# A change to a kernel

A Trainium2 kernel in raw Bass for eight cores. Each change is traced through the code before it is run; then its result is given, and at the end why.

## The inputs

The reference program's inputs, by name, type and shape, before any split over the cores:

~~~text
L0_attn_a_x: float32 [8, 512, 128]
L0_attn_a_qkv_w: float32 [384, 128]
L0_attn_a_qkv_b: float32 [384]
L0_attn_a_proj_w: float32 [128, 128]
L0_attn_a_proj_b: float32 [128]
L0_attn_b_Wq: float32 [16, 128, 64]
L0_attn_b_Wk: float32 [16, 128, 64]
L0_attn_b_Wv: float32 [16, 128, 64]
L0_attn_b_Wo: float32 [16, 64, 128]
L0_attn_b_bq: float32 [16, 64]
L0_attn_b_bk: float32 [16, 64]
L0_attn_b_bv: float32 [16, 64]
L0_attn_b_bo: float32 [128]
L0_ffn_ln_gamma: float32 [128]
L0_ffn_ln_beta: float32 [128]
L0_ffn_fc1_q: int32 [128, 512]
L0_ffn_fc1_scales: float32 [1, 512]
L0_ffn_fc1_bias: float32 [512]
L0_ffn_fc2_q: int32 [512, 128]
L0_ffn_fc2_scales: float32 [4, 128]
L0_ffn_fc2_bias: float32 [128]
~~~

## The kernel

This version passes the check below. Parts that the changes do not touch are left out, as marked.

~~~python
from contextlib import ExitStack
import numpy as np
import concourse.bass as bass
from concourse import mybir
F32 = mybir.dt.float32
F32R = mybir.dt.float32r
BF16 = mybir.dt.bfloat16
I32 = mybir.dt.int32
ALU = mybir.AluOpType
ACT = mybir.ActivationFunctionType
AX = mybir.AxisListType
CORES = 8
P = 128
D = 128
B, N = 8, 512
TT = N // P
EPS = 1e-5
HA, DA = 16, 8
HL = HA // CORES
# ... lines 20 to 23 left out
TOK = P // DA
UNITS = NG * GP * TT
AHEAD = 20
HB, DB = 16, 64
NP = HB // 2
FF = 512
FT = FF // P
FU = 2
NU = N // FU
TU = TT // FU
SCALE_A = float(DA) ** -0.5
SCALE_B = float(DB) ** -0.5
MASKED = -1e30
R = range(2)
FIRST = {"wqk": 64, "wv": 32, "bqk": 1, "bv": 1, "mask_q": 1, "mask_k": 1, "ones_k": 1, "sel_out": 36,
         "ident": P, "sel_q": P, "sel_k": P, "rot": N}
LATER = {"wp": P, "gb": 2, "b1": FT, "bq": HB, "bk": HB, "bv": NP}
# ... lines 41 to 45 left out
def wait(eng, sem, v):
    if v > 0:
        eng.wait_ge(sem, v)
def tiles_of(c):
    return slice(c, TT, FU)
class FeedForward:
    def __init__(self, nc, ctx, spent, banks, out_banks):
        self.banks, self.out_banks = banks, out_banks
        sb = lambda n, s, t: [ctx.enter_context(nc.sbuf_tensor(f"f_{n}{c}", s, t)) for c in range(FU)]
# ... lines 55 to 67 left out
        cut = lambda start, n: [spent[:, start + c * n:start + (c + 1) * n] for c in range(FU)]
        self.HT = cut(0, NU)
        self.XN3 = [x.rearrange("p (t n) -> p t n", t=TU) for x in cut(FU * NU, NU)]
        self.Y = [x.rearrange("p (f n) -> p f n", f=FT) for x in cut(HB * DB, FT * NU)]
        sem = lambda n: ctx.enter_context(nc.semaphore(f"f_{n}"))
# ... lines 73 to 99 left out
        self.x_biased = sem("x_biased")
    def count(self, layer, c, of=1, k=None):
        return (layer * FU + c) * of + (of if k is None else k)
def program(nc, d, out):
    with ExitStack() as ctx:
        sb = lambda n, s, t: ctx.enter_context(nc.sbuf_tensor(n, s, t))
        sem = lambda n: ctx.enter_context(nc.semaphore(n))
# ... lines 107 to 111 left out
        later = lambda n: C2[:, columns(LATER, n)]
# ... lines 113 to 117 left out
        RAW = sb("b_raw", [P, HB * DB + NP * 2 * P], F32)
        WV = RAW[:, 0:HB * DB]
        WQK = RAW[:, HB * DB:].rearrange("p (j q n) -> p j q n", j=NP, q=2)
# ... lines 121 to 125 left out
        WVH = sb("b_wv_hi", [P, HB * DB], F32R)
        WVL = sb("b_wv_lo", [P, HB * DB], F32R)
# ... lines 128 to 134 left out
        XA = sb("x_all", [P, B, TT, P], F32)
# ... lines 136 to 149 left out
        NMW = [sb(f"a_neg_max{r}", [P, TT, P], F32) for r in R]
# ... lines 151 to 153 left out
        OX = sb("a_o_rows", [ROWS, GP, TOK, DA], F32)
        OCT = sb("a_o_cols", [P, N], F32)
        MH = DB
        XTH = sb("b_xt_hi", [P, N], F32R)
        XTL = sb("b_xt_lo", [P, N], F32R)
        Q1 = [sb(f"b_q1_{r}", [P, 2, N], F32R) for r in R]
        K1 = [sb(f"b_k1_{r}", [P, 2, N], F32R) for r in R]
        Q2 = [sb(f"b_q2_{r}", [P, 2, N], F32R) for r in R]
        K2 = [sb(f"b_k2_{r}", [P, 2, N], F32R) for r in R]
# ... lines 163 to 167 left out
        RDC = [sb(f"b_recip_den{r}", [P, P], F32) for r in R]
# ... lines 169 to 174 left out
        KS = [K1[g // 2][:, g % 2, :] for g in range(NG)]
# ... lines 176 to 179 left out
        PA = [PR[h][:, 0:2, :] for h in R]
        PB = [PR[h][:, 2, :] for h in R]
        DS = [PR[h][:, 3, 0:N - P] for h in R]
        Z = [PR[2][:, r, :] for r in R]
        RD = [PR[2][:, 2 + r, :] for r in R]
# ... lines 185 to 188 left out
        pV = [bank[4], bank[4], bank[7], bank[7]]
        pSel = [(bank[7], bank[5]), (bank[3], bank[2]), (bank[7], bank[7]), (bank[7], bank[7])]
        SET = [0, 1, 0, 0]
        BEFORE = [-1, -1, 0, 2]
        bM, bA, bB, bZ, bO, bT = bank[0:2], bank[2:4], bank[4], bank[5], bank[6], bank[7]
        first_in = sem("first_in")
        tables_in = sem("tables_in")
        wide_in = sem("wide_in")
        later_in = sem("later_in")
        ffn_w_in = sem("ffn_w_in")
        b_w_in = sem("b_w_in")
        arrived = [sem(f"xa_in{k}") for k in range(NG + 1)]
        xa_in = [arrived[k] for k in (0, 1, 2, 2, 3, 3, 4, 4)]
        x_in = sem("x_in")
        pool_set = sem("pool_set")
        v_set = sem("v_set")
        nm_set = sem("nm_set")
        w_step = sem("w_step")
        ffn_ready = sem("ffn_ready")
        wv_ready = sem("wv_ready")
        bias_wide = sem("bias_wide")
        bias_sum = sem("bias_sum")
        bias_total = sem("bias_total")
        x_biased = sem("x_biased")
        masks_set = sem("masks_set")
        wqk_ready = sem("wqk_ready")
        a_stats_done = sem("a_stats_done")
        a_mv_done = sem("a_mv_done")
        a_var_done = sem("a_var_done")
        a_neg_done = sem("a_neg_done")
        a_rstd_done = sem("a_rstd_done")
        xn_ready = sem("a_xn_ready")
        xn_by_pool = sem("a_xn_by_pool")
        xt_turned = sem("a_xt_turned")
        xt_copied = sem("a_xt_copied")
        qk_done = sem("a_qk_done")
        v_done = sem("a_v_done")
        rot_done = sem("a_rot_done")
        v_ready = sem("a_v_ready")
        vt_copied = sem("a_vt_copied")
        v_turned = sem("a_v_turned")
        hi_done = sem("a_hi_done")
        lo_done = sem("a_lo_done")
        sel_copied = sem("a_sel_copied")
        sel_done = sem("a_sel_done")
        less_done = sem("a_less_done")
        stacked = sem("a_stacked")
        pairs_set = sem("a_pairs_set")
        pairs_in = sem("a_pairs_in")
        pair_copied = sem("a_pair_copied")
        max_filled = sem("a_max_filled")
        max_reduced = sem("a_max_reduced")
        max_turned = sem("a_max_turned")
        max_added = sem("a_max_added")
        s_filled = sem("a_s_filled")
        exp_done = sem("a_exp_done")
        pv_done = sem("a_pv_done")
        ot_copied = sem("a_ot_copied")
        o_turned = sem("a_o_turned")
        o_recip = sem("a_o_recip")
        o_done = sem("a_o_done")
        oc_turned = sem("a_oc_turned")
        oc_copied = sem("a_oc_copied")
        q_mm = sem("b_q_mm")
# ... lines 253 to 258 stand in the diff
        sm_filled = sem("b_sm_filled")
        sm_reduced = sem("b_sm_reduced")
        nm_turned = sem("b_nm_turned")
        max_in = sem("b_max_in")
        st_filled = sem("b_st_filled")
        b_exp = sem("b_exp")
        probs_masked = sem("b_probs_masked")
        den_step = sem("b_den_step")
        b_pv = sem("b_pv")
        den_done = sem("b_den")
        den_spread = sem("b_den_spread")
        z_copied = sem("b_z_copied")
        rd_copied = [sem(f"b_rd_copied{r}") for r in R]
        recip_done = sem("b_recip")
        z_done = sem("b_z")
        wo_done = sem("b_wo")
        x_added = sem("b_x_added")
        stored = sem("stored")
# ... lines 277 to 284 stand in the diff
        STEPS = {
            "turn_x0": {2: -12, 3: 8}, "turn_x1": {2: -7, 3: 11},
            "project": {1: -19, 2: -6, 3: 13},
            "rotate": {1: -19, 2: -6, 3: 12},
            "project_v": {0: -18, 1: -11, 2: -4, 3: 14},
            "turn_v": {0: -13, 1: -8, 2: -2, 3: 15},
            "values": {0: -13, 1: -6, 2: -2, 3: 14},
            "select_q": {1: -16, 2: 0, 3: 17}, "select_k": {1: -12, 2: 4, 3: 20},
        }
        LAST_STATISTICS = -AHEAD
        LATE_BATCHES = 3
        LAST_STEP = UNITS + 9
        POOL_FROM = 3
        FILL = {UNITS + 3: 6, UNITS + 5: 10, UNITS + 7: 6}
        FFN_STEP = 41
        def unit_at(k, stage):
            return next((u for u, step in STEPS[stage].items() if step == k), None)
        def at_step(k, offset):
            g, rest = divmod(k - offset, GP * TT)
            return g if rest == 0 and 0 <= g < NG else None
        def score_bank(n):
            return pS[n % 2] if n < UNITS - GP * TT else (*pS, *pM[0:2])[n % 4]
        def max_bank(i, part):
            return (*bM, bT if i == 0 else bZ)[part]
        def projected_b(i, qk):
            return bA[qk] if i == 0 else bO if (i, qk) == (1, 0) else bM[qk]
        @block.sync
        def _(sp):
            def load_batches(b, n):
                src = d["x_all"][b:b + n].rearrange("b (p t) d -> p b (t d)", t=TT)
                dst = XA[:, b:b + n].rearrange("p b t d -> p b (t d)")
                sp.dma_start(dst, src).then_inc(xa_in[b], 16)
            def copy_pairs(g):
                sp.wait_ge(stacked, 2 * g + 2)
                if g < 3:
                    sp.wait_ge(pairs_set, g + 1)
                else:
                    sp.wait_ge(s_filled, GP * TT)
                for p in range(GP) if g else (2, 3):
                    rows = slice(32 * p, 32 * p + 32)
                    sp.dma_start(KP[g][p][rows].bitcast(F32), KS[g][rows].bitcast(F32)).then_inc(pairs_in, 16)
            def copy_high(i):
                sp.wait_ge(b_hi, hi_count(i, 0, 1))
                sp.dma_start(Q2[i % 2][0:DB].bitcast(F32), Q1[i % 2][0:DB].bitcast(F32)).then_inc(copied[i % 2], 16)
            def spread_recip(i):
                r = i % 2
                sp.wait_ge(recip_done, i + 1)
                wait(sp, z_done, i - 1)
                for h in R:
                    for t in range(TT):
                        row = 32 * t + 16 * h
                        sp.dma_start(RD[r][h * DB:(h + 1) * DB, t * P:(t + 1) * P],
                                     RDC[r][row:row + 1, :].unsqueeze(1).broadcast_to([1, DB, P])).then_inc(rd_copied[r], 16)
            split = columns(FIRST, "sel_q").start
            load_batches(0, 1)
            sp.dma_start(C1[:, 0:split], d["first"][:, 0:split]).then_inc(first_in, 16)
            load_batches(1, 1)
            sp.dma_start(C1[:, split:], d["first"][:, split:]).then_inc(tables_in, 16)
            load_batches(2, 2)
            load_batches(4, 2)
            sp.dma_start(CW[:], d["wide"].partition_broadcast(P)).then_inc(wide_in, 16)
            load_batches(6, 2)
            sp.dma_start(X[:], d["x_own"].rearrange("(t p) d -> p t d", p=P)).then_inc(x_in, 16)
            sp.dma_start(C2[:], d["later"]).then_inc(later_in, 16)
            sp.dma_start(Q1W[:], d["fc1_q"]).then_inc(ffn_w_in, 16)
# ... lines 350 to 360 left out
            for c in range(FU):
# ... lines 362 to 364 left out
            sp.wait_ge(stored, 16 * FU)
        @block.gpsimd
        def _(pool):
# ... lines 368 to 420 left out
                pool.wait_ge(s_filled, 3 * GP * TT)
                nc.gpsimd.tensor_tensor(WL[:, j:j + 2], WQK[:, j:j + 2], WH[:, j:j + 2].bitcast(F32), ALU.subtract)\
                    .then_inc(wqk_ready, 1)
            def spread_bias():
                pool.wait_ge(later_in, 16)
                for j in range(NP):
                    last = nc.gpsimd.tensor_copy(BVW[:, j, :], later("bv")[:, j:j + 1].broadcast_to([P, P]))
                last.then_inc(bias_wide, 1)
            def bias_x():
                pool.wait_ge(x_in, 16)
                pool.wait_ge(wide_in, 16)
                nc.gpsimd.tensor_tensor(X[:], X[:], wide("bp").unsqueeze(1).broadcast_to([P, TT, P]), ALU.add)\
                    .then_inc(x_biased, 1)
            def masks():
                nc.gpsimd.memset(MQ[:], MASKED).then_inc(masks_set, 1)
                nc.gpsimd.memset(SPREAD[:], 1.0).then_inc(masks_set, 1)
                nc.gpsimd.memset(GATHER[:], 0.0).then_inc(masks_set, 1)
                nc.gpsimd.memset(EYE[:], 1.0).then_inc(masks_set, 1)
                pool.wait_ge(masks_set, 4)
                nc.gpsimd.affine_select(out=MQ[:], in_=MQ[:], compare_op=ALU.is_gt, fill=0.0, base=0,
                                        pattern=[[0, 2], [1, P]], channel_multiplier=-1).then_inc(masks_set, 1)
                nc.gpsimd.affine_select(out=EYE[:], in_=EYE[:], compare_op=ALU.is_equal, fill=0.0, base=0,
                                        pattern=[[-1, P]], channel_multiplier=1).then_inc(masks_set, 1)
                nc.gpsimd.affine_select(out=SPREAD[:].rearrange("p t (h c) -> p t h c", h=2),
                                        in_=SPREAD[:].rearrange("p t (h c) -> p t h c", h=2),
                                        compare_op=ALU.is_equal, fill=0.0, base=0,
                                        pattern=[[-32, TT], [-16, 2], [0, DB]], channel_multiplier=1)\
                    .then_inc(masks_set, 1)
                nc.gpsimd.memset(GATHER[:, 0, 0:16], 1.0).then_inc(masks_set, 1)
                nc.gpsimd.memset(GATHER[:, 1, 16:32], 1.0).then_inc(masks_set, 1)
            def roots(layer, c):
                pool.wait_ge(F.var_done, F.count(layer, c))
                for k in (1, 0):
                    nc.gpsimd.tensor_tensor(F.rstd[c][:, k, :], F.var[c][:, k, :], MINUS_HALF[:, 0:TU], ALU.pow)\
                        .then_inc(F.rstd_done, 1)
            def residual(layer, c):
                pool.wait_ge(F.xn_ready, F.count(layer, c))
                nc.gpsimd.tensor_tensor(F.XR[c][:], F.XN[c][:], B2H[:].unsqueeze(1).broadcast_to([P, TU, P]), ALU.add)\
                    .then_inc(F.xs_ready, 1)
                pool.wait_ge(F.xs_ready, F.count(layer, c))
                nc.gpsimd.tensor_tensor(F.XR[c][:], F.XR[c][:], X[:, tiles_of(c), :], ALU.add).then_inc(F.xr_ready, 1)
            def root3(layer, c):
                pool.wait_ge(F.var3_done, F.count(layer, c))
                nc.gpsimd.tensor_tensor(F.rstd3[c][:], F.ve3[c][:], MINUS_HALF[:, 0:TU], ALU.pow)\
                    .then_inc(F.rstd3_done, 1)
            def bias_out(layer, c):
                pool.wait_ge(F.xn3_ready, F.count(layer, c))
                pool.wait_ge(bias_total, 1)
                nc.gpsimd.tensor_tensor(X[:, tiles_of(c), :], X[:, tiles_of(c), :],
                                        BOV[:].unsqueeze(1).broadcast_to([P, TU, P]), ALU.add).then_inc(F.x_biased, 1)
            def mask_probs(i, h, part):
                pool.wait_ge(b_exp, i * 4 + h * 2 + part + 1)
                blocks = PA[h][:, :, 0:P] if part == 0 else \
                    PB[h].rearrange("p (a n) -> p a n", n=P)[:, 0:TT:TT - 1, :]
                nc.gpsimd.affine_select(out=blocks, in_=blocks, compare_op=ALU.is_ge, fill=0.0, base=0,
                                        pattern=[[0, 2], [1, P]], channel_multiplier=-1).then_inc(probs_masked, 1)
            def den_first(i, h):
                pool.wait_ge(probs_masked, i * 4 + h * 2 + 1)
                wait(pool, den_done, i)
                nc.gpsimd.tensor_tensor(DS[h][:], PA[h][:, 0, P:N], PA[h][:, 1, 0:N - P], ALU.add).then_inc(den_step, 1)
            def den_rest(i, h):
                pool.wait_ge(probs_masked, i * 4 + h * 2 + 2)
                for k in range(2):
                    pool.wait_ge(den_step, i * 6 + h * 3 + k + 1)
# ... lines 485 to 490 stand in the diff
                nc.gpsimd.memset(NMW[r][:], 0.0).then_inc(nm_set, 1)
            pairs_zero(0)
            for g in range(NG):
                nc.gpsimd.memset(VS[g][:], 0.0).then_inc(v_set, 1)
            pool.wait_ge(v_set, NG)
            for g in range(NG):
                nc.gpsimd.memset(VS[g][:, :, :, DA:DA + 1], 1.0).then_inc(v_set, 1)
            pool.wait_ge(pool_set, 2)
            for b in range(BPG):
                root(b)
            pool.wait_ge(xn_ready, BPG)
            pairs_zero(1)
            for b in range(BPG, 2 * BPG):
                root(b)
            norm(1, range(1, BPG))
            root(2 * BPG)
            root(2 * BPG + 1)
            norm(2)
            bias_x()
            for b in range(3 * BPG, B):
                root(b)
            pairs_zero(2)
            norm(3)
            ffn_weights()
            value_weights()
            for j in range(0, NP, 2):
                query_weights_hi(j)
            spread_bias()
            masks()
            roots(0, 0)
            residual(0, 0)
            for j in range(0, NP, 2):
                query_weights_lo(j)
            roots(0, 1)
            residual(0, 1)
# ... lines 526 to 538 stand in the diff
            for c in range(FU):
                roots(1, c)
            for c in range(FU):
                residual(1, c)
        @block.tensor
        def _(pe):
            def turn_x(u, bl):
                if (b := u * BPG + bl) < POOL_FROM:
                    pe.wait_ge(xn_ready, b + 1)
                else:
                    pe.wait_ge(xn_by_pool, b - POOL_FROM + 1)
                if u == 1 or u > 1 and bl == 1:
                    pe.wait_ge(xt_copied, bl + 1 if u == 1 else u * BPG + 1)
                elif u > 1:
                    pe.wait_ge(stacked, 2 * u if u == 3 else 1)
                for t in range(TT):
                    last = nc.tensor.transpose(pT[u][bl][:, t * P:(t + 1) * P], XN[SET[u]][:, bl, t, :], IDENT)
                last.then_inc(xt_turned, 1)
            def project(u):
                pe.wait_ge(xt_copied, BPG * (u + 1))
                for rot in range(2):
                    for bl in range(BPG):
                        k = (rot * BPG + bl) * 32
                        last = nc.tensor.matmul(pQK[u][k:k + 32, :], first("wqk")[:, rot * 32:(rot + 1) * 32],
                                                XT[SET[u]][:, bl, :], start=True, stop=True)
                last.then_inc(qk_done, 1)
            def project_v(u):
                pe.wait_ge(rot_done, u + 1)
                if u == 1:
                    pe.wait_ge(v_ready, 1)
                for bl in range(BPG):
                    last = nc.tensor.matmul(pV[u][32 * bl:32 * bl + 32, :], first("wv"), XT[SET[u]][:, bl, :],
                                            start=True, stop=True)
                last.then_inc(v_done, 1)
            def turn_v(u):
                pe.wait_ge(vt_copied, u + 1)
                w = BPG * 32
                for t in range(TT):
                    last = nc.tensor.transpose(pV[u][:, t * w:(t + 1) * w], VT[:, t * P:(t + 1) * P], IDENT[0:w, 0:w])
                last.then_inc(v_turned, 1)
            def select(u, qk):
                pe.wait_ge(hi_done, u + 1)
                pe.wait_ge(lo_done, u + 1)
                pe.wait_ge(sel_copied, 1)
                if u > 1 and qk == 0:
                    pe.wait_ge(v_ready, u + 1)
                elif u > 1:
                    pe.wait_ge(stacked, 2 * u + 1)
                rows = SEL[:, qk * P:(qk + 1) * P]
                for part in range(2):
                    last = nc.tensor.matmul(pSel[u][qk][:], rows, PARTS[SET[u]][part],
                                            start=(part == 0), stop=(part == 1))
                last.then_inc(sel_done, 1)
            def max_unit(n):
                g, p, qt = n // (GP * TT), n // TT % GP, n % TT
                wait(pe, max_reduced, n - 2)
                tokens = slice(qt * P, (qt + 1) * P)
                if n < 2 * TT:
                    pe.wait_ge(pair_copied, p + 1)
                else:
                    pe.wait_ge(pairs_in, 16 * (GP * (g + 1) - 2))
                nc.tensor.matmul(pM[n % 3][:], QS[g][:, tokens], KP[g][p], start=True, stop=True).then_inc(max_filled, 1)
            def keep_busy(n, to):
                pe.wait_ge(sel_copied, 1)
                for _ in range(n):
# ... lines 604 to 608 left out
            def turn_max(g):
                pe.wait_ge(max_reduced, (g + 1) * GP * TT)
                wait(pe, max_added, g)
                wait(pe, oc_copied, g - 1)
# ... lines 613 to 615 left out
            def score_unit(n):
# ... lines 617 to 620 left out
                if n < UNITS - GP * TT + 2:
                    wait(pe, exp_done, n - 1)
# ... lines 623 to 629 left out
            def pv(g, kt):
                pe.wait_ge(exp_done, (g * TT + kt + 1) * GP)
                if kt == 0:
                    pe.wait_ge(v_ready, max(g + 1, 2))
                    wait(pe, ot_copied, g)
# ... lines 635 to 638 left out
            def turn_out(g, half):
                if half == 0:
                    pe.wait_ge(ot_copied, g + 1)
                    pe.wait_ge(max_added, min(g + 2, NG))
                    wait(pe, oc_copied, g)
                for j in range(half * TOK // 2, (half + 1) * TOK // 2):
# ... lines 645 to 657 left out
            def project_out(c):
                a, _ = F.banks[c]
                pe.wait_ge(oc_copied, NG // FU * (c + 1))
# ... lines 661 to 665 left out
                for k in range(TU):
                    t = c + k * FU
                    last = nc.tensor.matmul(a[:, k * P:(k + 1) * P], OCT[:, t * P:(t + 1) * P], later("wp"),
# ... lines 669 to 678 left out
            def fc1_tiles(c, part):
                return [(slice((2 * part + k) * P, (2 * part + k + 1) * P), F.banks[c][part][:, k * NU:(k + 1) * NU])
                        for k in range(2)]
            def fc1_hi(layer, c, part):
                pe.wait_ge(F.ht_copied, F.count(layer, c, 2, 1 + part))
                pe.wait_ge(ffn_ready, 3)
                for k, (w, to) in enumerate(fc1_tiles(c, part)):
                    nc.tensor.matmul(to, W1H[:, w], F.HTH[c][:], start=(k == 0), stop=False, skip_group_check=True)
                    nc.tensor.matmul(to, W1L[:, w], F.HTH[c][:], start=False, stop=False, skip_group_check=True)
            def fc1_lo(layer, c, part):
                pe.wait_ge(F.ht_lo, F.count(layer, c))
                for w, to in fc1_tiles(c, part):
                    nc.tensor.matmul(to, W1H[:, w], F.HTL[c][:], start=False, stop=True, skip_group_check=True)\
                        .then_inc(F.fc1_done, 1)
            def fc2(layer, c):
                to = F.out_banks[c]
                for t in range(FT):
                    pe.wait_ge(F.silu_done, F.count(layer, c, FT, t + 1))
                    for k in range(TU):
                        last = nc.tensor.matmul(to[:, k * P:(k + 1) * P], F.Y[c][:, t, k * P:(k + 1) * P], W2[:, t, :],
                                                start=(t == 0 and k == 0), stop=(t == FT - 1), skip_group_check=True)
                last.then_inc(F.fc2_done, 1)
            def turn_xt(layer, c):
                _, b = F.banks[c]
                pe.wait_ge(F.xn3_ready, F.count(layer, c))
                for k in range(TU):
                    last = nc.tensor.transpose(b[:, k * P:(k + 1) * P], F.XN3[c][:, k, :], IDENT)
                last.then_inc(F.xt_turned, 1)
            def values(layer, c, k):
                t = c + k * FU
                pe.wait_ge(F.xt_hi, F.count(layer, c))
                pe.wait_ge(wv_ready, 1)
                xt = slice(t * P, (t + 1) * P)
                for half in range(2):
                    to = v_banks[c][k][half][:]
                    w = slice(half * N, (half + 1) * N)
                    if k > 0:
                        pe.wait_ge(F.v_copied, F.count(layer, c, 2 * TU, 2 * k + half - 1))
                    if (c, k, half) == (1, 1, 1):
                        pe.wait_ge(b_lo, 6)
                    nc.tensor.matmul(to, XTH[:, xt], WVH[:, w], start=True, stop=False)
                    nc.tensor.matmul(to, XTH[:, xt], WVL[:, w], start=False, stop=False)
                    if half == 0:
                        pe.wait_ge(F.xt_lo, F.count(layer, c))
                    nc.tensor.matmul(to, XTL[:, xt], WVH[:, w], start=False, stop=True).then_inc(F.v_mm, 1)
            def sum_bias(j):
                pe.wait_ge(bias_wide, 1)
                pe.wait_ge(b_w_in, 48)
                pe.wait_ge(stacked, 2 * NG)
                nc.tensor.matmul(bank[7][:, 0:P], BVW[:, j, :], WO[:, j, :], start=(j == 0), stop=(j == NP - 1))\
                    .then_inc(bias_sum, 1)
            def project_b(i, qk):
                if qk == 0:
                    pe.wait_ge(wqk_ready, i // 2 + 1)
                if (i, qk) == (1, 0):
                    pe.wait_ge(F.v_copied, 2 * TU)
                else:
                    wait(pe, sm_reduced, 6 * i - 2 + qk)
                to = projected_b(i, qk)[:]
                nc.tensor.matmul(to, WH[:, i, qk, :], XTH[:], start=True, stop=False)
                nc.tensor.matmul(to, WL[:, i, qk, :], XTH[:], start=False, stop=False)
                pe.wait_ge(F.xt_lo, F.count(0, 1))
                nc.tensor.matmul(to, WH[:, i, qk, :], XTL[:], start=False, stop=True)\
                    .then_inc((q_mm, k_mm)[qk], 1)
# ... lines 743 to 752 stand in the diff
                if h == 0 and part == 2:
                    if i < 2:
                        pe.wait_ge(F.v_copied, F.count(0, i, 2 * TU, 2 * TU - 1))
                    wait(pe, z_copied, i - 1)
                elif h == 1:
                    pe.wait_ge(sm_reduced, i * 6 + part + 1)
                to = max_bank(i, part)
                for qt, keys in ((0, to[:, 0:256]), (1, to[:, 256:512])) if part == 0 else \
                        ((part + 1, to[:, 0:(part + 2) * P]),):
                    nc.tensor.matmul(keys, Q1[r][:, h, qt * P:(qt + 1) * P], K1[r][:, h, 0:max(256, (qt + 1) * P)],
                                     start=(part > 0 or qt == 0), stop=False, skip_group_check=True)
                if part == 0:
                    both = to[:].rearrange("p (a n) -> p a n", n=P)[:, 0:TT:TT - 1, :]
                    last = nc.tensor.matmul(both, EYE[:], MQ[:], start=False, stop=True, skip_group_check=True)
                else:
                    last = nc.tensor.matmul(keys[:, qt * P:(qt + 1) * P], EYE[:], MQ[:, 0, :], start=False, stop=True,
                                            skip_group_check=True)
                last.then_inc(sm_filled, 1)
            def turn_max_b(i):
                pe.wait_ge(sm_reduced, i * 6 + 6)
                if i == 0:
                    pe.wait_ge(F.v_copied, 2 * TU)
                wait(pe, recip_done, i - 1)
                for qt in range(TT):
                    last = nc.tensor.transpose(bT[:, qt * P:(qt + 1) * P], NM[i % 2][:, qt, :], IDENT)
                last.then_inc(nm_turned, 1)
            def scores_b(i, h, part):
                r = i % 2
                if h == 0 and part == 0:
                    pe.wait_ge(b_lo, i * 4 + 4)
                    pe.wait_ge(copied[r], (i // 2 + 1) * 16)
                    pe.wait_ge(max_in, i + 1)
                wait(pe, b_exp, i * 4 + h * 2 + part - 1)
                if (i, h, part) == (0, 0, 1):
                    pe.wait_ge(F.v_copied, 2 * TU + 2)
                for kt in (2 * part, 2 * part + 1):
                    q0 = min(kt * P, 256)
                    n = N - q0
                    to = bA[kt][:, 0:n] if part == 0 else bB[:, (kt - 2) * 256:(kt - 2) * 256 + n]
                    keys = slice(kt * P, (kt + 1) * P)
                    nc.tensor.matmul(to, K1[r][:, h, keys], Q1[r][:, h, q0:N], start=(kt < 3), stop=False,
                                     skip_group_check=True)
                    last = nc.tensor.matmul(to, K2[r][:, h, keys], Q2[r][:, h, q0:N], start=False, stop=True,
                                            skip_group_check=True)
                last.then_inc(st_filled, 1)
            def pv_b(i, kt):
                pe.wait_ge(probs_masked, i * 4 + (3 if kt < 2 else 4))
                if kt == 0:
                    wait(pe, z_copied, i)
                for h in R:
                    probs = PA[h][:, kt, 0:N - kt * P] if kt < 2 else \
                        PB[h][:, (kt - 2) * 256 + (kt - 2) * P:(kt - 1) * 256]
                    v = VB[:, kt, (2 * i + h) * DB:(2 * i + h + 1) * DB]
                    last = nc.tensor.matmul(bZ[h * DB:(h + 1) * DB, kt * P:N], v, probs,
                                            start=(kt == 0), stop=(kt == TT - 1), skip_group_check=True)
                last.then_inc(b_pv, 1)
            def denominators(i):
                pe.wait_ge(max_in, min(i + 2, NP))
                wait(pe, recip_done, i)
                if i == NP - 1:
                    pe.wait_ge(z_done, i)
                for h in R:
                    pe.wait_ge(den_step, i * 6 + h * 3 + 3)
                    for t in range(TT):
# ... lines 817 to 845 left out
            for k in range(-AHEAD, LAST_STEP):
# ... lines 847 to 870 left out
                for half in range(2):
                    if (g := at_step(k, 20 + half)) is not None:
                        turn_out(g, half)
# ... lines 874 to 964 left out
            for c in range(FU):
                fc2(1, c)
        @block.scalar
        def _(act):
            def copy_xt(u, bl):
                act.wait_ge(xt_turned, u * BPG + bl + 1)
                wait(act, qk_done, BEFORE[u] + 1)
                wait(act, v_done, BEFORE[u] + 1)
                nc.scalar.activation(XT[SET[u]][:, bl, :], pT[u][bl][:], ACT.Copy).then_inc(xt_copied, 1)
            def copy_vt(u):
                act.wait_ge(v_done, u + 1)
                wait(act, v_turned, u)
                nc.scalar.activation(VT[:], pV[u][0:BPG * 32, :], ACT.Identity, bias=first("bv")[0:BPG * 32])\
                    .then_inc(vt_copied, 1)
            def high(u):
                act.wait_ge(rot_done, u + 1)
                wait(act, sel_done, 2 * (BEFORE[u] + 1))
                nc.scalar.activation(PARTS[SET[u]][0], ROT[SET[u]], ACT.Copy).then_inc(hi_done, 1)
            def less(u, qk):
                act.wait_ge(sel_done, 2 * u + qk + 1)
                wait(act, stacked, 2 * u if qk == 0 else 2 * u + 1)
                bias = first("ones_k") if qk else 0.0
                nc.scalar.activation(LESS[SET[u]].bitcast(F32R), pSel[u][qk][:], ACT.Identity,
                                     scale=first(("mask_q", "mask_k")[qk]), bias=bias).then_inc(less_done, 1)
            def copy_pair(p):
                act.wait_ge(stacked, 2)
                act.wait_ge(pairs_set, 1)
                rows = slice(32 * p, 32 * p + 32)
                nc.scalar.activation(KP[0][p][rows], KS[0][rows].bitcast(F32), ACT.Copy).then_inc(pair_copied, 1)
            def exp_unit(n):
                g, kt, p = n // (GP * TT), n // GP % TT, n % GP
                act.wait_ge(s_filled, n + 1)
                wait(act, pv_done, (g - 1) * TT + kt + 1)
                nc.scalar.activation(PR[kt][:, p, :], score_bank(n)[:], ACT.Exp, scale=SCALE_A).then_inc(exp_done, 1)
            def copy_out(g):
                act.wait_ge(pv_done, (g + 1) * TT)
                wait(act, o_turned, 2 * g)
                nc.scalar.activation(OT[:], pO[:], ACT.Copy).then_inc(ot_copied, 1)
            def copy_rows(g):
                act.wait_ge(oc_turned, g + 1)
                w = BPG * ROWS
                dst = OCT[:].rearrange("p (h n) -> p h n", h=HL)[:, :, g * w:(g + 1) * w]
                nc.scalar.activation(dst, pX[:, 0:HL * w].rearrange("p (h n) -> p h n", h=HL), ACT.Copy)\
                    .then_inc(oc_copied, 1)
            def copy_ht(layer, c):
                _, b = F.banks[c]
                act.wait_ge(F.ht_turned, F.count(layer, c))
                act.wait_ge(later_in, 16)
                act.wait_ge(wv_ready, 1)
                g, s = later("gb")[:, 0:1], later("gb")[:, 1:2]
                nc.scalar.activation(F.HTH[c][:], b[:, 0:NU], ACT.Identity, scale=g, bias=s).then_inc(F.ht_copied, 1)
                nc.scalar.activation(F.HT[c][:], b[:, 0:NU], ACT.Identity, scale=g, bias=s).then_inc(F.ht_copied, 1)
            def silu(layer, c, t):
                act.wait_ge(F.fc1_done, F.count(layer, c, FT, t // 2 * 2 + 2))
                act.wait_ge(wqk_ready, 2 * c + 2)
                src = F.banks[c][t // 2][:, t % 2 * NU:(t % 2 + 1) * NU]
                nc.scalar.activation(F.Y[c][:, t, :], src, ACT.Silu, bias=later("b1")[:, t:t + 1])\
                    .then_inc(F.silu_done, 1)
            def xt_columns(c, tensor):
                return tensor[:].rearrange("p (t n) -> p t n", t=TT)[:, tiles_of(c), :]
            def turn_hi(layer, c):
                _, b = F.banks[c]
                act.wait_ge(F.xt_turned, F.count(layer, c))
                nc.scalar.activation(xt_columns(c, XTH), b[:, 0:NU].rearrange("p (t n) -> p t n", t=TU), ACT.Copy)\
                    .then_inc(F.xt_hi, 1)
            def copy_v(layer, c, k):
                for half in range(2):
                    act.wait_ge(F.v_mm, F.count(layer, c, 2 * TU, 2 * k + half + 1))
                    nc.scalar.activation(VB[:, c + k * FU, half * N:(half + 1) * N], v_banks[c][k][half][:], ACT.Copy)\
                        .then_inc(F.v_copied, 1)
            def high_b(i, qk, heads=R):
                r = i % 2
                dst, bias = ((Q1, "bq"), (K1, "bk"))[qk]
# ... lines 1038 to 1047 stand in the diff
                wait(act, st_filled, 4 * (i - 1))
                both = bT[0:2, :].rearrange("p (o n) -> p o n", o=1).to_broadcast([2, 2, N])
                nc.scalar.activation(Q2[i % 2][MH:MH + 2], both, ACT.Copy).then_inc(max_in, 1)
            def exp_b(i, h, part):
                act.wait_ge(st_filled, i * 4 + h * 2 + part + 1)
                if part == 0:
                    wait(act, b_pv, 4 * i)
                    wait(act, den_done, i)
                    for kt in range(2):
                        n = N - kt * P
                        last = nc.scalar.activation(PA[h][:, kt, 0:n], bA[kt][:, 0:n], ACT.Exp, scale=SCALE_B)
                    last.then_inc(b_exp, 1)
                else:
                    nc.scalar.activation(PB[h][:], bB[:], ACT.Exp, scale=SCALE_B).then_inc(b_exp, 1)
            def copy_z(i):
                act.wait_ge(b_pv, TT * (i + 1))
                wait(act, wo_done, i - 1)
                nc.scalar.activation(Z[i % 2], bZ[:], ACT.Copy).then_inc(z_copied, 1)
            def load_table(function):
                act.wait_ge(pool_set, 2)
                nc.scalar.activation(UNUSED[:], MINUS_HALF[:, 0:1], function)
            copy_xt(0, 0)
            copy_xt(0, 1)
            act.wait_ge(tables_in, 16)
            start = columns(FIRST, "sel_q").start
            nc.scalar.activation(SEL[:], C1[:, start:start + 2 * P], ACT.Copy).then_inc(sel_copied, 1)
            high(0)
            less(0, 0)
            less(0, 1)
            copy_xt(1, 0)
            copy_pair(0)
            copy_pair(1)
            copy_xt(1, 1)
            load_table(ACT.Exp)
            for k in range(-AHEAD, LAST_STEP):
                if 0 <= k < UNITS:
                    exp_unit(k)
                if (u := unit_at(k, "turn_x0")) is not None:
                    copy_xt(u, 0)
                if (u := unit_at(k, "turn_x1")) is not None:
                    copy_xt(u, 1)
                if (u := unit_at(k, "rotate")) is not None:
                    high(u)
                if (u := unit_at(k, "project_v")) is not None:
                    copy_vt(u)
                for qk in range(2):
                    if (u := unit_at(k, ("select_q", "select_k")[qk])) is not None:
                        less(u, qk)
                if (g := at_step(k, 18)) is not None:
                    copy_out(g)
                if (g := at_step(k, 24)) is not None:
                    copy_rows(g)
                if k == FFN_STEP + 11:
                    copy_ht(0, 0)
                if k == UNITS + 3:
                    for t in range(FT):
                        silu(0, 0, t)
            copy_ht(0, 1)
            for t in range(FT):
                silu(0, 1, t)
            load_table(ACT.Exp)
            turn_hi(0, 0)
            copy_v(0, 0, 0)
            turn_hi(0, 1)
            copy_v(0, 0, 1)
            act.wait_ge(s_filled, UNITS)
            for h in R:
# ... lines 1115 to 1137 left out
            for c in range(FU):
                copy_ht(1, c)
            for c in range(FU):
# ... lines 1141 to 1143 left out
        def _(dve):
# ... lines 1145 to 1166 left out
            def rotate(u):
                dve.wait_ge(qk_done, u + 1)
                wait(dve, hi_done, BEFORE[u] + 1)
# ... lines 1170 to 1187 left out
            def reduce_unit(n):
                g, p, qt = n // (GP * TT), n // TT % GP, n % TT
                dve.wait_ge(max_filled, n + 1)
                if p == 0 and qt == 0:
                    wait(dve, max_turned, g - 1)
# ... lines 1193 to 1198 left out
            def finish(g):
# ... lines 1200 to 1203 left out
                wait(dve, oc_turned, g)
                for m in range(4):
                    part = slice(32 * m, 32 * m + 32)
                    dst = OX[:, :, m:TOK:4, :].rearrange("r h k d -> r k h d")
                    last = nc.vector.tensor_tensor(dst, o[part, :, 0:32].rearrange("p k (h d) -> p k h d", h=GP),
                                                   RDA[part].unsqueeze(3).broadcast_to([32, 4, GP, DA]), ALU.mult)
                last.then_inc(o_done, 1)
            def x_middle(c):
                a, _ = F.banks[c]
                dve.wait_ge(F.projected, F.count(0, c))
                dve.wait_ge(x_biased, 1)
# ... lines 1215 to 1217 left out
            def unit_statistics(c, stats, stats_done):
                for k in range(TU):
                    last = nc.vector.bn_stats(stats[c][:, k, :], X[:, c + k * FU, :])
# ... lines 1221 to 1238 left out
            def normalize(out_, mv, rstd, c):
                for k in range(TU):
                    last = nc.vector.tensor_scalar(out_[c][:, k, :], X[:, c + k * FU, :], mv[c][:, k, 0:1],
# ... lines 1242 to 1271 left out
            def zero_rows(stack):
                dve.wait_ge(s_filled, 2 * GP * TT if stack is K2 else UNITS)
                nc.vector.memset(stack[1][DB:].bitcast(F32), 0.0).then_inc(stacks_set, 1)
            def pick_rows():
                dve.wait_ge(stacks_set, 1)
                dve.wait_ge(first_in, 16)
                for r in R:
                    for h in R:
# ... lines 1280 to 1282 left out
            def low_b(i, qk, heads=R):
                r = i % 2
                for h in heads:
                    dve.wait_ge(b_hi, hi_count(i, qk, h))
                    hi, bias = ((Q1, "bq"), (K1, "bk"))[qk]
                    dst = Q1[r][DB:2 * DB, h, :] if qk == 0 else K2[r][0:DB, h, :]
                    nc.vector.scalar_tensor_tensor(dst, projected_b(i, qk)[h * DB:(h + 1) * DB, :],
                                                   later(bias)[0:DB, 2 * i + h:2 * i + h + 1],
                                                   hi[r][0:DB, h, :].bitcast(F32), ALU.add, ALU.subtract)\
                        .then_inc(b_lo, 1)
            def reduce_b(i, h, part):
                r = i % 2
                dve.wait_ge(sm_filled, i * 6 + h * 3 + part + 1)
                if h == 0 and part == 0:
                    wait(dve, nm_turned, i - 1)
# ... lines 1298 to 1305 left out
            def recip_den(i):
                r = i % 2
                dve.wait_ge(den_done, i + 1)
                wait(dve, rd_copied[r], RD_STEP * (i // 2))
                nc.vector.reciprocal(RDC[r][:], bT[:, 0:P]).then_inc(recip_done, 1)
            def den_first(i, h):
                dve.wait_ge(probs_masked, i * 4 + h * 2 + 1)
                dve.wait_ge(den_done, i)
                nc.vector.tensor_tensor(DS[h][:], PA[h][:, 0, P:N], PA[h][:, 1, 0:N - P], ALU.add).then_inc(den_step, 1)
            def den_rest(i, h):
                dve.wait_ge(probs_masked, i * 4 + h * 2 + 2)
                for k in range(2):
                    dve.wait_ge(den_step, i * 6 + h * 3 + k + 1)
                    cols = slice(P + k * P, N - P)
                    nc.vector.tensor_tensor(DS[h][:, cols], DS[h][:, cols], PB[h][:, k * 3 * P:k * 2 * P + 2 * P],
                                            ALU.add).then_inc(den_step, 1)
# ... lines 1322 to 1331 left out
            def add_out(c):
                dve.wait_ge(wo_done, NP)
                dve.wait_ge(F.x_biased, F.count(0, c))
# ... lines 1335 to 1407 left out
            for h in R:
# ... lines 1409 to 1411 left out
            for h in R:
# ... lines 1413 to 1415 left out
            for i in range(NP):
# ... lines 1417 to 1423 left out
                for h in R:
# ... lines 1425 to 1429 left out
            for h in R:
# ... lines 1431 to 1436 left out
            for c in range(FU):
# ... lines 1438 to 1448 left out
            for c in range(FU):
                x_final(1, c)
def shape_constants():
    half = DA // 2
# ... lines 1453 to 1458 left out
    assert sin.shape[0] == 2 * half
# ... lines 1460 to 1479 left out
def lay_out(i):
    c = np.ascontiguousarray
    shared = {
# ... lines 1483 to 1487 left out
        "wv_b": c(i["L0_attn_b_Wv"].transpose(1, 0, 2).reshape(D, HB * DB)),
        "wo": c(i["L0_attn_b_Wo"].reshape(HB * DB, D)),
# ... lines 1490 to 1499 left out
    shared["later"] = c(np.concatenate([parts[n] for n in LATER], 1))
# ... lines 1501 to 1503 left out
    cores = []
    for core in range(CORES):
# ... lines 1506 to 1527 left out
    cores = lay_out({name: np.asarray(a) for name, a in inputs.items()})
# ... lines 1529 to 1535 left out
~~~

## The check

Each version is built for the chip and then run in the instruction-level simulator with its race detector on. The run must end, and the outputs must be finite and agree with the reference within bounds. A version can fail by a data race, a semaphore race, a deadlock, NaN or inf, wrong values, a read of memory that it has not written, or a refusal by the build. The simulator fills memory that was never written with NaN and refuses most reads of bytes that still belong to an earlier tile.

## Change 1, to the kernel above

~~~diff
--- before.py
+++ after.py
@@ -253,6 +253,7 @@
         k_mm = sem("b_k_mm")
         b_hi = sem("b_hi")
         b_lo = sem("b_lo")
+        keys_doubled = sem("b_keys_doubled")
         copied = [sem(f"b_copied{r}") for r in R]
         stacks_set = sem("b_stacks_set")
         rows_picked = sem("b_rows_picked")
@@ -277,8 +278,7 @@
         pairs = [(bank[7], bank[6]), (bank[0], bank[1])]
         RD_STEP = 16 * 2 * TT
         def hi_count(i, qk, h):
-            before = 3 * h if i == 0 else (1 + qk) * h + 2 * qk
-            return 6 * i + before + (1 + (2 * qk if i == 0 else qk))
+            return 4 * i + 1 + (2 * h + qk if i == 0 else 2 * qk + h)
         F = FeedForward(nc, ctx, RAW, pairs, (bank[4], bank[2]))
         v_banks = [[pairs[0], pairs[0]], [(bZ, bB), (bZ, bO)]]
         block = ctx.enter_context(nc.Block())
@@ -485,6 +485,12 @@
                     cols = slice(P + k * P, N - P)
                     nc.gpsimd.tensor_tensor(DS[h][:, cols], DS[h][:, cols], PB[h][:, k * 3 * P:k * 2 * P + 2 * P],
                                             ALU.add).then_inc(den_step, 1)
+            def double_keys(i):
+                for h in R:
+                    pool.wait_ge(b_hi, hi_count(i, 1, h))
+                    wait(pool, st_filled, 4 * (i - 1))
+                    nc.gpsimd.tensor_copy(K1[i % 2][DB:, h, :], K1[i % 2][0:DB, h, :].bitcast(F32)).then_inc(keys_doubled, 1)
+                pool.wait_ge(keys_doubled, 2 * i + 2)
             nc.gpsimd.memset(MINUS_HALF[:], -0.5).then_inc(pool_set, 1)
             nc.gpsimd.memset(ZERO[:], 0.0).then_inc(pool_set, 1)
             for r in R:
@@ -526,13 +532,19 @@
             root3(0, 0)
             bias_out(0, 0)
             root3(0, 1)
+            double_keys(0)
             bias_out(0, 1)
+            pool.wait_ge(F.x_biased, FU)
+            double_keys(1)
             for i in range(NP - 1):
                 for h in R:
                     mask_probs(i, h, 0)
                     den_first(i, h)
                     mask_probs(i, h, 1)
                     den_rest(i, h)
+                if i + 2 < NP:
+                    pool.wait_ge(den_step, 6 * i + 6)
+                    double_keys(i + 2)
             for h in R:
                 for part in range(2):
                     mask_probs(NP - 1, h, part)
@@ -743,10 +755,10 @@
             def smax_unit(i, h, part):
                 r = i % 2
                 if h == 0 and part == 0:
-                    pe.wait_ge(b_hi, hi_count(i, 1, 0))
+                    pe.wait_ge(keys_doubled, 2 * i + 1)
                     pe.wait_ge(b_lo, i * 4 + (1 if i == 0 else 2))
                 elif h == 1 and part == 0:
-                    pe.wait_ge(b_hi, hi_count(i, 1, 1))
+                    pe.wait_ge(keys_doubled, 2 * i + 2)
                     pe.wait_ge(b_lo, i * 4 + (3 if i == 0 else 2))
                 elif h == 0 and part == 1 and i > 0:
                     pe.wait_ge(b_lo, i * 4 + 4)
@@ -1038,10 +1050,9 @@
                 act.wait_ge((q_mm, k_mm)[qk], i + 1)
                 wait(act, st_filled, 4 * (i - 1))
                 for h in heads:
-                    for half in range(1 + qk):
-                        nc.scalar.activation(dst[r][half * DB:(half + 1) * DB, h, :], projected_b(i, qk)[h * DB:(h + 1) * DB, :],
-                                             ACT.Identity, bias=later(bias)[0:DB, 2 * i + h:2 * i + h + 1])\
-                            .then_inc(b_hi, 1)
+                    nc.scalar.activation(dst[r][0:DB, h, :], projected_b(i, qk)[h * DB:(h + 1) * DB, :],
+                                         ACT.Identity, bias=later(bias)[0:DB, 2 * i + h:2 * i + h + 1])\
+                        .then_inc(b_hi, 1)
             def max_rows(i):
                 act.wait_ge(nm_turned, i + 1)
                 act.wait_ge(stacks_set, 2)
~~~

### Trace

1. The diff, in order.
 - New semaphore `keys_doubled`.
 - `hi_count` is rewritten for 4 increments of `b_hi` per pair instead of 6.
 - New Pool function `double_keys(i)`: reads `K1[i%2][0:64]`, writes `K1[i%2][64:128]`, increments `keys_doubled`.
 - Pool order: `double_keys(0)` goes before `bias_out(0, 1)`. A wait on `F.x_biased` and `double_keys(1)` follow it. `double_keys(i + 2)` comes after each `den_rest(i, 1)`, behind a wait on `den_step`.
 - `smax_unit`: two PE waits move from `b_hi` to `keys_doubled`.
 - `high_b`: the `half` loop is gone, so ACT writes only rows 0 to 63.

2. Do the counts of `b_hi` match? The old formula for i = 0 gave q0 = 1, k0 = 3, q1 = 4, k1 = 6, so ACT's order there is q0, k0, q1, k1. The new `1 + 2*h + qk` gives 1, 2, 3, 4. For i = 1 the old order is q0 = 7, q1 = 8, k0 = 10, k1 = 12, and the new `5 + 2*qk + h` gives 5, 6, 7, 8. For i = 7 it gives 29 to 32, and 8*4 = 32 increments in all. `copy_high(0)` waits for 3 (q1) and `copy_high(1)` for 6 (q1). `low_b` uses the same function. The counts agree.

3. Is the new operand legal? `nc.gpsimd.tensor_copy(K1[..][DB:, h, :], K1[..][0:DB, h, :].bitcast(F32))` has 64 partitions by 512 elements on each side, all in SBUF, with starts 64 and 0. No PSUM is involved, which the Trainium skill's PSUM page forbids to GpSimd. Pool already writes F32R tensors such as `WL`. The source was already written as F32R, so the copy keeps its values. No space is added.

4. Does a full-height read of `K1` find both halves? `smax_unit(i, 0, 0)` waits for `keys_doubled >= 2*i + 1`; h = 1 waits for `2*i + 2`. For i = 0 that is 1 and 2, for i = 3 it is 7 and 8, for i = 7 it is 15 and 16. Pool's increments come h = 0 first, and the skill's PSUM page gives GpSimd a strict FIFO queue. Each copy also waits for `b_hi` of its own (i, 1, h), so PE inherits the order behind ACT's write of rows 0 to 63. `scores_b(i)` waits for `max_in`, which follows the reductions of all six `smax_unit` results. Both halves are then present.

5. Q1 and projected banks: do they lose cover with the dropped PE wait? For i > 0, `keys_doubled = 2*i + 1` implies `b_hi >= 4*i + 3`, covering q0 and q1; `b_lo >= 4*i + 2` covers DVE's reads of the q bank before `bM[0]` is overwritten. `bM[1]`, the k bank, is overwritten at part 1, after `b_lo >= 4*i + 4`. The last `low_b` behind that value waited for `b_hi` of k1. For i = 0 the projections are in `bA`, first overwritten by `scores_b` after `b_lo >= 4`. Covered.

6. Does Pool overwrite rows still being read? `double_keys(2)` waits for `st_filled >= 4`, the end of pair 0's scores; `double_keys(7)` waits for 24, the end of pair 5's, and 5 shares the buffer with 7. The matching `smax_unit` reads come earlier on PE. In reverse, ACT's `high_b(i + 2)` writes rows that Pool read for pair i. It waits for `st_filled >= 4*(i + 1)`, and PE had already waited for `keys_doubled = 2*i + 2`. Both directions close.

7. `K1` also holds `KS` in the first half of the kernel. Could `double_keys(0)` or `(1)` reach it early? ACT passes `act.wait_ge(s_filled, UNITS)` before its printed block for the heads, PE had waited for `pairs_in`, and Pool waits for `b_hi`. The chain orders it.

8. Can Pool block itself at the start? `double_keys(0)` needs `b_hi` 2 and 4, from `project_b(0, ..)`. That needs `wqk_ready` and `F.xt_lo`; Pool's work for these (`roots`, both `root3` calls, weights) is already issued. `bias_out(0, 1)` is needed by `add_out`, behind `wo_done >= NP`. `bias_total` was already demanded by `bias_out(0, 0)`. `F.x_biased` reaches 2 from the two calls. No cycle is visible.

9. `double_keys(1)` now stands before `mask_probs(0, ..)`. Is pair 1's key projection behind a consumer of masked probabilities? `project_b(1, 1)` waits for `sm_reduced >= 5`, that is pair 0's units, which need only `keys_doubled` 2. `smax_unit(1, 0, 2)` writes `bZ` with `z_copied >= 0`, so it has to precede `pv_b(0, 0)` on PE, or the passing version would destroy pair 0's `bZ`. `denominators(0)` waits for `max_in >= 2`, also after pair 1's maxima. Both consumers of masked results thus lie later on PE.

10. Middle trip, i = 2: after `den_rest(2, 1)` Pool waits for `den_step >= 18` (three per head, six per pair) and then enters `double_keys(4)`, holding back `mask_probs(3)`. It needs `high_b(4)`, hence `st_filled >= 12` (pair 2's scores) and `project_b(4, 1)`, with `sm_reduced >= 23` (pair 3's units, on `keys_doubled` 8, given after pair 1). `smax_unit(4, 0, 2)` waits for `z_copied >= 3` and writes `bZ`, so it lies between `copy_z(2)` and `pv_b(3, 0)`. `denominators(3)` waits for `max_in >= 5`, which is pair 4. So PE's pair 4 projection is ahead of every use of pair 3's masks.

11. On ACT, could `high_b(4)` follow `copy_z(3)`? `copy_z(3)` needs `b_pv >= 16`, which needs `pv_b(3)`, which follows `smax_unit(4)`, which in the old code already needed `high_b(4)`. That order would have hung the old code too, so it is excluded. `exp_b(3, h, 0)` needs `b_pv` 12 and `den_done` 3, which concern pair 2 or earlier, whose masks and sums Pool has finished. The exact schedules on PE and ACT are left out, yet these waits pin the relevant order.

12. Last trip: i = 5 doubles pair 7 and i = 6 doubles none. Total 16 increments, as the last wait asks. `pool.wait_ge(keys_doubled, 2*i + 2)` drains Pool's own copies; the first `DS` work reads nothing that a copy wrote.

13. Weighing: no fault followed. The riskiest new access is Pool's write of `K1[i % 2][DB:]` against earlier PE reads, closed by `wait(pool, st_filled, 4 * (i - 1))`, with readers closed by `pe.wait_ge(keys_doubled, ...)`. The remaining risk is a cycle through an unprinted queue order, against which the `bZ` and `max_in` waits argue. The forecast is a pass.

Verdict before the run: it passes the check (chance of passing: 86 in 100).

### Result

The version passed the check. It also gave the right result on a Trainium2 chip.

## Why change 1 passed

A near version failed with a data race:

~~~text
RaceCondition: Serialization hazard (Pool instruction with Q7 core 0 writing SBUF partitions 64-79 then Pool instruction with Q7 core 4 writing SBUF partitions 64-79): the earlier instruction is Pool instruction #108 and engine Pool is only synchronized with Pool instructions through #106 when the current instruction issues; two Q7 cores both reading, or both writing, the same 16 SBUF partitions at the same time can corrupt data and hang the Pool engine (seen on trn2 hardware). Make the Pool engine wait for the earlier instruction's completion before it issues the current one.
Earlier instruction:
[cut]
~~~

From that version to this one:

~~~diff
--- before.py
+++ after.py
@@ -486,8 +486,10 @@
                     nc.gpsimd.tensor_tensor(DS[h][:, cols], DS[h][:, cols], PB[h][:, k * 3 * P:k * 2 * P + 2 * P],
                                             ALU.add).then_inc(den_step, 1)
-            def double_keys(i, h):
-                pool.wait_ge(b_hi, hi_count(i, 1, h))
-                wait(pool, st_filled, 4 * (i - 1))
-                nc.gpsimd.tensor_copy(K1[i % 2][DB:, h, :], K1[i % 2][0:DB, h, :].bitcast(F32)).then_inc(keys_doubled, 1)
+            def double_keys(i):
+                for h in R:
+                    pool.wait_ge(b_hi, hi_count(i, 1, h))
+                    wait(pool, st_filled, 4 * (i - 1))
+                    nc.gpsimd.tensor_copy(K1[i % 2][DB:, h, :], K1[i % 2][0:DB, h, :].bitcast(F32)).then_inc(keys_doubled, 1)
+                pool.wait_ge(keys_doubled, 2 * i + 2)
             nc.gpsimd.memset(MINUS_HALF[:], -0.5).then_inc(pool_set, 1)
             nc.gpsimd.memset(ZERO[:], 0.0).then_inc(pool_set, 1)
@@ -531,9 +533,8 @@
             bias_out(0, 0)
             root3(0, 1)
-            for h in R:
-                double_keys(0, h)
+            double_keys(0)
             bias_out(0, 1)
-            for h in R:
-                double_keys(1, h)
+            pool.wait_ge(F.x_biased, FU)
+            double_keys(1)
             for i in range(NP - 1):
                 for h in R:
@@ -542,7 +543,7 @@
                     mask_probs(i, h, 1)
                     den_rest(i, h)
-                for h in R:
-                    if i + 2 < NP:
-                        double_keys(i + 2, h)
+                if i + 2 < NP:
+                    pool.wait_ge(den_step, 6 * i + 6)
+                    double_keys(i + 2)
             for h in R:
                 for part in range(2):
~~~

The tightest place is the copy into `K1[i % 2][DB:, h, :]`. Its output starts at partition 64, so Q7 core 0 writes 64-79. In a 128-partition Pool instruction such as `bias_out`, core 4 writes those partitions. The message supplies the deciding rule: Pool must wait for the earlier instruction to complete. The GPSIMD skill page adds that consecutive Pool instructions are no barrier between cores.

After the copies, `pool.wait_ge(keys_doubled, 2 * i + 2)` keeps this. The near version lacked it. Its message, core 0 then core 4 with #108 unsynchronized, fits a copy of pair 0 followed by `bias_out(0, 1)`. That pair is likely, since the instructions are cut.

The opposite direction is also closed. `F.x_biased >= 2` precedes `double_keys(1)`, and `den_step >= 6 * i + 6` precedes `double_keys(i + 2)`. Before `double_keys(0)`, the `b_hi` wait depends on `F.xt_lo` for chunk 1. Through the normalization that should depend on `root3(0, 1)`, though that DVE code is left out. Each core works in order, so `root3(0, 1)` complete means `bias_out(0, 0)` complete. The two copies of one pair use the same core map. Whether the waits before copies are each needed is not run.

The trace in hindsight. The forecast was right, but the real risk was never tested: no step asks which Q7 core writes which partitions. Step 12 quotes the closing wait and says it "drains Pool's own copies", then weighs it only by data read. Step 13 calls `wait(pool, st_filled, 4 * (i - 1))` the line for the riskiest access; that line guards PE's reads, while the near version kept it and still raced.

Step 1 is false in "after each `den_rest(i, 1)`": of i = 0 to 6, only 0 to 5 double keys, as step 12 says. The other counts hold: 4 `b_hi` per pair, 32 in all, 16 `keys_doubled`.

Steps 7 to 11 rest partly on left-out orders; the pass settles their doubt about a cycle in the simulator, and the separate chip result shows a completed run.

To carry over. When a Pool compute instruction with an output starting at partition 64 is put among full-height ones, map the Q7 cores from each operand's start and check for a completion wait before and after it, even where no data is shared.
